# Reordering of the per-turn side jobs and their assignment to the three shared PSUM banks

A Trainium2 kernel in raw Bass, reviewed for correctness before it was run.

## The reference

~~~python
import numpy as np
import jax
import jax.numpy as jnp
def _softmax(x, axis=-1):
    return jax.nn.softmax(x, axis=axis)
def _gelu(x):
    return jax.nn.gelu(x, approximate=True)
def _silu(x):
    return jax.nn.silu(x)
def _sigmoid(x):
    return jax.nn.sigmoid(x)
def _layernorm(x, axis=-1, eps=1e-05):
    m = jnp.mean(x, axis=axis, keepdims=True)
    v = jnp.var(x, axis=axis, keepdims=True)
    return (x - m) / jnp.sqrt(v + eps)
def _scatter_add(tgt, idx, src, axis=0):
    return tgt.at[idx].add(src)
def _segment_sum(src, seg, n):
    return jax.ops.segment_sum(src, seg, n)
kernel_name = 'mk_adj_preln_d2_adj_r2_a4334b'
def setup_inputs(seed: int=0):
    np.random.seed(seed)
    _w = jnp.asarray
    def _rec_inputs():
        import jax
        import jax.numpy as jnp
        _gk = jax.random.key(seed)
        x = -0.0005207 + 1.001 * jax.random.normal(jax.random.fold_in(_gk, 1), (32, 256, 256), jnp.float32)
        _a = jax.random.bernoulli(jax.random.fold_in(_gk, 2), 0.0078125, (32, 256, 256))
        _a = jnp.logical_or(_a, jnp.swapaxes(_a, -1, -2))
        _a = jnp.logical_or(_a, jnp.eye(256, dtype=bool))
        adj = _a
        return (x, adj)
    x, adj = _rec_inputs()
    def _L0_gnn_setup():
        import jax, jax.numpy as jnp
        import numpy as np
        EMB = 256
        HEADS = 8
        HEAD_DIM = 64
        INNER = HEADS * HEAD_DIM
        B, S = (2, 1024)
        SCALE = HEAD_DIM ** (-0.5)
        MIN_SCORE = -1000000000.0
        LN_EPS = 1e-05
        key = jax.random.key(seed)
        ks = jax.random.split(key, 6)
        x = jax.random.normal(ks[0], (B, S, EMB), dtype=jnp.float32)
        graph_mask = jax.random.uniform(ks[1], (B, S, S)) < 0.05
        gamma = jnp.ones((EMB,), jnp.float32)
        beta = jnp.zeros((EMB,), jnp.float32)
        w_qkv = jax.random.normal(ks[2], (3 * INNER, EMB), jnp.float32) * EMB ** (-0.5)
        w_out = jax.random.normal(ks[3], (EMB, INNER), jnp.float32) * INNER ** (-0.5)
        b_out = jnp.zeros((EMB,), jnp.float32)
        return {'x': x, 'graph_mask': graph_mask, 'gamma': gamma, 'beta': beta, 'w_qkv': w_qkv, 'w_out': w_out, 'b_out': b_out}
    _L0_gnn_all = _L0_gnn_setup()
    _L0_gnn_in = {k: v for k, v in _L0_gnn_all.items() if k in ('gamma', 'beta', 'w_qkv', 'w_out', 'b_out')}
    del _L0_gnn_all
    def _L1_gnn_setup():
        import jax, jax.numpy as jnp
        import numpy as np
        QUERY_DIM = 256
        HEADS = 4
        DIM_HEAD = 64
        INNER = HEADS * DIM_HEAD
        B, N = (4, 1024)
        key = jax.random.key(seed)
        ks = jax.random.split(key, 6)
        s = 1.0 / np.sqrt(QUERY_DIM)
        x = jax.random.normal(ks[0], (B, N, QUERY_DIM), dtype=jnp.float32)
        adjacency_mask = jax.random.randint(ks[1], (B, N, N), 0, 2) > 0
        Wq = jax.random.normal(ks[2], (QUERY_DIM, INNER), dtype=jnp.float32) * s
        Wk = jax.random.normal(ks[3], (QUERY_DIM, INNER), dtype=jnp.float32) * s
        Wv = jax.random.normal(ks[4], (QUERY_DIM, INNER), dtype=jnp.float32) * s
        Wo = jax.random.normal(ks[5], (INNER, QUERY_DIM), dtype=jnp.float32) * (1.0 / np.sqrt(INNER))
        bo = jnp.zeros((QUERY_DIM,), dtype=jnp.float32)
        return {'x': x, 'adjacency_mask': adjacency_mask, 'Wq': Wq, 'Wk': Wk, 'Wv': Wv, 'Wo': Wo, 'bo': bo}
    _L1_gnn_all = _L1_gnn_setup()
    _L1_gnn_in = {k: v for k, v in _L1_gnn_all.items() if k in ('Wq', 'Wk', 'Wv', 'Wo', 'bo')}
    del _L1_gnn_all
    return {'x': x, 'adj': adj, 'L0_gnn_gamma': _L0_gnn_in['gamma'], 'L0_gnn_beta': _L0_gnn_in['beta'], 'L0_gnn_w_qkv': _L0_gnn_in['w_qkv'], 'L0_gnn_w_out': _L0_gnn_in['w_out'], 'L0_gnn_b_out': _L0_gnn_in['b_out'], 'L1_gnn_Wq': _L1_gnn_in['Wq'], 'L1_gnn_Wk': _L1_gnn_in['Wk'], 'L1_gnn_Wv': _L1_gnn_in['Wv'], 'L1_gnn_Wo': _L1_gnn_in['Wo'], 'L1_gnn_bo': _L1_gnn_in['bo']}
def reference(x, adj, L0_gnn_gamma, L0_gnn_beta, L0_gnn_w_qkv, L0_gnn_w_out, L0_gnn_b_out, L1_gnn_Wq, L1_gnn_Wk, L1_gnn_Wv, L1_gnn_Wo, L1_gnn_bo):
    import jax
    import jax.numpy as jnp
    def _L0_gnn_ref(x, graph_mask, gamma, beta, w_qkv, w_out, b_out):
        import jax, jax.numpy as jnp
        import numpy as np
        EMB = 256
        HEADS = 8
        HEAD_DIM = 64
        INNER = HEADS * HEAD_DIM
        B, S = (2, 1024)
        SCALE = HEAD_DIM ** (-0.5)
        MIN_SCORE = -1000000000.0
        LN_EPS = 1e-05
        bsz, seq_len, _ = x.shape
        mu = jnp.mean(x, axis=-1, keepdims=True)
        var = jnp.mean(jnp.square(x - mu), axis=-1, keepdims=True)
        h = (x - mu) * jax.lax.rsqrt(var + LN_EPS) * gamma + beta
        qkv = h @ w_qkv.T
        q, k, v = jnp.split(qkv, 3, axis=-1)
        q = q.reshape(bsz, seq_len, HEADS, HEAD_DIM)
        k = k.reshape(bsz, seq_len, HEADS, HEAD_DIM)
        v = v.reshape(bsz, seq_len, HEADS, HEAD_DIM)
        scores = jnp.einsum('bihd,bjhd->bhij', q, k) * SCALE
        eye = jnp.eye(seq_len, dtype=bool)[None]
        mask = graph_mask | eye
        scores = jnp.where(mask[:, None], scores, MIN_SCORE)
        probs = jax.nn.softmax(scores, axis=-1)
        out = jnp.einsum('bhij,bjhd->bihd', probs, v)
        out = out.reshape(bsz, seq_len, INNER)
        return out @ w_out.T + b_out
    def _L1_gnn_ref(x, adjacency_mask, Wq, Wk, Wv, Wo, bo):
        import jax, jax.numpy as jnp
        import numpy as np
        QUERY_DIM = 256
        HEADS = 4
        DIM_HEAD = 64
        INNER = HEADS * DIM_HEAD
        B, N = (4, 1024)
        scale = DIM_HEAD ** (-0.5)
        def split_heads(t):
            b, n, _ = t.shape
            return t.reshape(b, n, HEADS, DIM_HEAD).transpose(0, 2, 1, 3)
        q = split_heads(x @ Wq)
        k = split_heads(x @ Wk)
        v = split_heads(x @ Wv)
        sim = jnp.einsum('bhid,bhjd->bhij', q, k) * scale
        neg = -jnp.finfo(sim.dtype).max
        sim = jnp.where(adjacency_mask[:, None, :, :], sim, neg)
        attn = jax.nn.softmax(sim, axis=-1)
        out = jnp.einsum('bhij,bhjd->bhid', attn, v)
        out = out.transpose(0, 2, 1, 3).reshape(x.shape[0], x.shape[1], INNER)
        return out @ Wo + bo
    h = jnp.maximum(_layernorm(x, axis=-1), 0.0)
    x = x + _L0_gnn_ref(h, adj, L0_gnn_gamma, L0_gnn_beta, L0_gnn_w_qkv, L0_gnn_w_out, L0_gnn_b_out)
    h = jnp.maximum(_layernorm(x, axis=-1), 0.0)
    x = x + _L1_gnn_ref(h, adj, L1_gnn_Wq, L1_gnn_Wk, L1_gnn_Wv, L1_gnn_Wo, L1_gnn_bo)
    return x
_drawn_inputs = setup_inputs
def setup_inputs(seed=0):
    import zlib
    import numpy as np
    out = dict(_drawn_inputs(seed))
    spreads = {'L0_gnn_gamma': (1.0, 0.2),
     'L0_gnn_beta': (0.0, 0.1),
     'L0_gnn_b_out': (0.0, 0.1),
     'L1_gnn_bo': (0.0, 0.1)}
    factors = {}
    for name, (base, spread) in spreads.items():
        noise = np.random.default_rng([zlib.crc32(name.encode()), seed]).standard_normal(out[name].shape)
        drawn = base * np.exp(spread * noise) if base else spread * noise
        out[name] = jnp.asarray(drawn.astype(out[name].dtype))
    for name, factor in factors.items():
        out[name] = (out[name] * factor).astype(out[name].dtype)
    return out
~~~

## The kernel before

This version passed the check below.

Parts that the change does not touch are left out, as marked.

~~~python
from contextlib import ExitStack
import concourse.bass as bass
from concourse import mybir
ALU = mybir.AluOpType
ACT = mybir.ActivationFunctionType
F32 = mybir.dt.float32
F32R = mybir.dt.float32r
BF16 = mybir.dt.bfloat16
U8 = mybir.dt.uint8
P = 128
HEAD = 64
PAIR = 2 * HEAD
EPS = 1e-5
MASKED = -3.0e38
LOWEST = -3.4e38
def graph_attention(nc, x, adj, w0, wo0, w1, wo1, gamma, beta, bias0, bias1, out):
    G, N, D = x.shape
    T = N // P
    K = D // P
    assert T == 2 and K == 2
    INNER0 = w0.shape[1] // 3
    INNER1 = w1.shape[1] // 3
    PAIRS0 = INNER0 // PAIR
    PAIRS1 = INNER1 // PAIR
    STEPS = PAIRS0 + PAIRS1
    SCALE = HEAD ** -0.5
    FIRST_TURN, LAST_TURN = -2, G + 1
    FULL_FIRST, FULL_LAST = 3, G - 4
    LOOPS = (FULL_LAST - FULL_FIRST + 1) // 2
    def exists(g):
        return 0 <= g < G
    def clamp(g):
        return min(max(g, 0), G)
    def step_exists(n, s):
        return exists(n) if s < PAIRS0 else exists(n - 1)
    def pairs_before(n, s):
        return (PAIRS0 * clamp(n) + PAIRS1 * clamp(n - 1) + (min(s, PAIRS0) if exists(n) else 0)
                + (max(s - PAIRS0, 0) if exists(n - 1) else 0))
    JOBS = {
        ("qk0", 0): (0, 1), ("qk0", 1): (1, 1), ("turn1", 0): (2, -1), ("out1", 0): (0, -2),
        ("qk1", 0): (1, -1), ("qk0", 2): (2, 1), ("v1", 0): (0, -1), ("qk0", 3): (1, 1),
        ("qk1", 1): (2, -1), ("turn0", 0): (0, 2), ("v0", 0): (1, 1), ("v0", 1): (0, 1), ("out0", 0): (2, 0),
    }
    EARLY = [[("qk0", 0)], [("turn1", 0), ("out1", 0)], [("qk0", 2)], [("qk0", 3)],
             [("turn0", 0), ("v0", 0)], [("out0", 0)]]
    LATE = [[("qk0", 1)], [("qk1", 0)], [("v1", 0)], [("qk1", 1)], [("v0", 1)], []]
    assert [j for s in range(STEPS) for j in EARLY[s] + LATE[s]] == list(JOBS)
    BANKS = 3
    SPLIT = ("qk0", "qk1", "turn0", "turn1")
    def job_exists(n, job):
        return exists(n + JOBS[job][1])
    def bank_jobs_before(n, job):
        bank, total = JOBS[job][0], 0
        for other, (b, shift) in JOBS.items():
            if b == bank:
                total += clamp(n + shift)
        for other in JOBS:
            if other == job:
                return total
            if JOBS[other][0] == bank and job_exists(n, other):
                total += 1
    def bank_jobs_through(n, job):
        return bank_jobs_before(n, job) + job_exists(n, job)
    def splits_before(n, job):
        total = sum(clamp(n + shift) for (name, _), (_, shift) in JOBS.items() if name in SPLIT)
        for other in JOBS:
            if other == job:
                return total
            if other[0] in SPLIT and job_exists(n, other):
                total += 1
    class Turn:
        def __init__(self, first, register=None):
            self.first, self.register = first, register
        def graph(self, shift):
            g = self.first + shift
            return g if self.register is None else self.register * 2 + g
        def rows(self, array, shift):
            g = self.first + shift
            return array[g] if self.register is None else array[g:][self.register * 2]
        def has(self, shift):
            return exists(self.first + shift)
    def after(turn, f):
        a = f(turn.first)
        if turn.register is None:
            return a
        assert a > 0
        per_pass = f(turn.first + 2) - a
        for m in range(turn.first, FULL_LAST - 1, 2):
            assert f(m + 2) - f(m) == per_pass
        return turn.register * per_pass + a
    def past(turn, f):
        if turn.register is None and f(turn.first) <= 0:
            return None
        return after(turn, f)
    def graphs(turn, shift):
        return after(turn, lambda n: clamp(n + shift + 1))
    def filled(turn, job):
        return after(turn, lambda n: bank_jobs_before(n, job) + 1)
    def drained(turn, job, later=0):
        return after(turn, lambda n: bank_jobs_through(n - later, job))
    def run(eng, one_turn):
        for n in range(FIRST_TURN, FULL_FIRST):
            one_turn(Turn(n))
        with eng.Fori(0, LOOPS) as i:
            one_turn(Turn(FULL_FIRST, i))
            one_turn(Turn(FULL_FIRST + 1, i))
        for n in range(FULL_LAST + 1, LAST_TURN + 1):
            one_turn(Turn(n))
    x_d = x.rearrange("g (t p) d -> g p t d", p=P)
    adj_d = adj.rearrange("g (t p) m -> g p t m", p=P)
    out_d = out.rearrange("g (t p) d -> g p t d", p=P)
    with ExitStack() as ctx:
        def sb(name, shape, dt=F32):
            return ctx.enter_context(nc.sbuf_tensor(name, shape, dt))
        def bank(name):
            return ctx.enter_context(nc.psum_tensor(name, [P, 512], F32))
        def sem(name):
            return ctx.enter_context(nc.semaphore(name))
        W0, WO0 = 0, K * 3 * INNER0
        W1 = WO0 + PAIRS0 * D
        WO1 = W1 + K * 3 * INNER1
        WEND = WO1 + PAIRS1 * D
        weights = sb("weights", [P, WEND])
        weights_hi = sb("weights_hi", [P, WEND], F32R)
        weights_lo = sb("weights_lo", [P, WEND], F32R)
        def weight_views(tile):
            return (tile[:, W0:WO0].rearrange("p (k c) -> p k c", k=K),
                    tile[:, WO0:W1].rearrange("p (k c) -> p k c", k=PAIRS0),
                    tile[:, W1:WO1].rearrange("p (k c) -> p k c", k=K),
                    tile[:, WO1:WEND].rearrange("p (k c) -> p k c", k=PAIRS1))
        w0_raw, wo0_raw, w1_raw, wo1_raw = weight_views(weights)
        w0_hi, wo0_hi, w1_hi, wo1_hi = weight_views(weights_hi)
        w0_lo, wo0_lo, w1_lo, wo1_lo = weight_views(weights_lo)
        identity = sb("identity", [P, P])
        off_diagonal = sb("off_diagonal", [P, T, N], BF16)
        gamma_col = sb("gamma_col", [P, K])
        beta_col = sb("beta_col", [P, K])
        bias0_rows = sb("bias0_rows", [P, T, D])
        bias1_rows = sb("bias1_rows", [P, T, D])
        minus_half = sb("minus_half", [P, T])
        carrier = sb("carrier", [P, STEPS + 3])
        x_in = sb("x_in", [P, T, D])
        relu_x = sb("relu_x", [P, T, D])
        h0 = sb("h0", [P, T, D])
        x_mid = sb("x_mid", [P, T, D])
        h1 = sb("h1", [P, T, D])
        stats = sb("stats", [P, 3, T, 6])
        moments = sb("moments", [P, 3, T, 2])
        eps_term = sb("eps_term", [P, 4, T])
        eps_tile = sb("eps_tile", [P, T])
        ln_scale = sb("ln_scale", [P, 2, T])
        x_again = sb("x_again", [P, T, D])
        residual0 = sb("residual0", [P, T, D])
        residual1 = sb("residual1", [P, T, D])
        y = sb("y", [P, T, D])
        adj0 = sb("adj0", [P, T, N], U8)
        adj1 = sb("adj1", [P, T, N], U8)
        mask_new = sb("mask_new", [P, T, N], BF16)
        mask0 = sb("mask0", [P, T, N], BF16)
        mask1 = sb("mask1", [P, T, N], BF16)
        h0T = sb("h0T", [P, K, N])
        h0T_hi = sb("h0T_hi", [P, 2, K, N], F32R)
        h0T_lo = sb("h0T_lo", [P, 2, K, N], F32R)
        h1T_hi = sb("h1T_hi", [P, K, N], F32R)
        h1T_lo = sb("h1T_lo", [P, K, N], F32R)
        qk0_hi = sb("qk0_hi", [P, 2, PAIRS0, 2 * N], F32R)
        qk0_lo = sb("qk0_lo", [P, 2, PAIRS0, 2 * N], F32R)
        qk1_hi = sb("qk1_hi", [P, PAIRS1, 2 * N], F32R)
        qk1_lo = sb("qk1_lo", [P, PAIRS1, 2 * N], F32R)
        values0 = sb("values0", [P, 2, T, INNER0])
        values1 = sb("values1", [P, T, INNER1])
        masked = sb("masked", [P, 2, 2, T, N])
        maxima = sb("maxima", [P, 2, 2, T])
        shift = sb("shift", [P, 2, 2, T])
        probs = sb("probs", [P, 2, 2, T, N])
        sums = sb("sums", [P, 2, 2, T])
        inverse = sb("inverse", [P, 2, 2, T])
        probsT = sb("probsT", [P, 2, 2, T, N])
        attn0_hi = sb("attn0_hi", [P, PAIRS0, N], F32R)
        attn0_lo = sb("attn0_lo", [P, PAIRS0, N], F32R)
        attn1_hi = sb("attn1_hi", [P, PAIRS1, N], F32R)
        attn1_lo = sb("attn1_lo", [P, PAIRS1, N], F32R)
        scores = [bank("scores_even"), bank("scores_odd")]
        turned = [bank("turned_even"), bank("turned_odd")]
        attended = bank("attended")
        jobs = [bank(f"jobs{b}") for b in range(BANKS)]
        w_loaded = [sem(f"w_loaded{c}") for c in range(4)]
        small_loaded = sem("small_loaded")
        x_loaded = sem("x_loaded")
        x_again_loaded = sem("x_again_loaded")
        adj0_loaded = sem("adj0_loaded")
        adj1_loaded = sem("adj1_loaded")
        y_stored = sem("y_stored")
        cleared = sem("cleared")
        constants = sem("constants")
        w_high = sem("w_high")
        w_low = sem("w_low")
        x_stats = sem("x_stats")
        x_moments = sem("x_moments")
        relu_written = sem("relu_written")
        relu_stats = sem("relu_stats")
        relu_moments = sem("relu_moments")
        eps0_written = sem("eps0_written")
        eps_squared_written = sem("eps_squared_written")
        var0_written = sem("var0_written")
        scale0_written = sem("scale0_written")
        h0_written = sem("h0_written")
        mid_stats = sem("mid_stats")
        mid_moments = sem("mid_moments")
        eps1_written = sem("eps1_written")
        scale1_written = sem("scale1_written")
        h1_written = sem("h1_written")
        residual0_written = sem("residual0_written")
        residual1_written = sem("residual1_written")
        mask_new_written = sem("mask_new_written")
        mask0_written = sem("mask0_written")
        mask1_written = sem("mask1_written")
        h0T_low = sem("h0T_low")
        high_written = sem("high_written")
        job_done = [sem(f"job_done{b}") for b in range(BANKS)]
        job_drained = [sem(f"job_drained{b}") for b in range(BANKS)]
        scores_done = sem("scores_done")
        scores_taken = sem("scores_taken")
        maxima_written = sem("maxima_written")
        shift_written = sem("shift_written")
        exps_written = sem("exps_written")
        inverse_written = sem("inverse_written")
        probs_written = sem("probs_written")
        turned_done = sem("turned_done")
        probsT_written = sem("probsT_written")
        attended_done = sem("attended_done")
        attn_high = sem("attn_high")
        attn_low = sem("attn_low")
        block = ctx.enter_context(nc.Block())
        def step_before(n, s):
            return (n, s - 1) if s else (n - 1, STEPS - 1)
        def has_step(turn, s):
            return step_exists(turn.first, s)
        def has_step_before(turn, s):
            return step_exists(*step_before(turn.first, s))
        @block.sync
        def _(sp):
            def load_weights():
                for c, (tile, source) in enumerate(((w0_raw, w0), (wo0_raw, wo0), (w1_raw, w1), (wo1_raw, wo1))):
                    sp.dma_start(tile, source.rearrange("(k p) c -> p k c", p=P)).then_inc(w_loaded[c], 16)
            def one_turn(turn):
# ... lines 247 to 258 left out
                if turn.has(-2):
                    sp.wait_ge(job_drained[JOBS["out1", 0][0]], drained(turn, ("out1", 0)))
                    sp.dma_start(turn.rows(out_d, -2), y[:, :, :]).then_inc(y_stored, 16)
            run(sp, one_turn)
            sp.wait_ge(y_stored, 16 * G)
        @block.gpsimd
        def _(pool):
# ... lines 266 to 302 left out
            def one_turn(turn):
                for s in range(STEPS):
                    if s == 0 and turn.has(-1):
                        scale1(turn)
                    if s == 2 and turn.has(-1):
                        old = past(turn, lambda n: bank_jobs_through(n, ("out1", 0)))
                        if old is not None:
                            pool.wait_ge(job_drained[JOBS["out1", 0][0]], old)
                        pool.wait_ge(job_drained[JOBS["out0", 0][0]], drained(turn, ("out0", 0), later=1))
                        pool.tensor_tensor(residual1[:, :, :], x_mid[:, :, :], bias1_rows[:, :, :],
                                           ALU.add).then_inc(residual1_written, 1)
                    if s == 3 and turn.has(0):
                        pool.wait_ge(x_again_loaded, 16 * graphs(turn, 0))
                        old = past(turn, lambda n: bank_jobs_through(n - 1, ("out0", 0)))
                        if old is not None:
                            pool.wait_ge(job_drained[JOBS["out0", 0][0]], old)
                        pool.tensor_tensor(residual0[:, :, :], x_again[:, :, :], bias0_rows[:, :, :],
                                           ALU.add).then_inc(residual0_written, 1)
# ... lines 321 to 327 left out
        def _(act):
# ... lines 329 to 357 left out
            def job(turn, j):
# ... lines 359 to 361 left out
                if not turn.has(g_shift):
                    return
                if name == "qk0":
                    act.wait_ge(job_done[b], filled(turn, j))
                    act.activation(qk0_hi[:, even, p, :], jobs[b][:, :], ACT.Copy).then_inc(high_written, 1)
                elif name == "qk1":
                    act.wait_ge(job_done[b], filled(turn, j))
                    act.activation(qk1_hi[:, p, :], jobs[b][:, :], ACT.Copy).then_inc(high_written, 1)
                elif name == "turn1":
                    act.wait_ge(job_done[b], filled(turn, j))
                    act.activation(h1T_hi[:, :, :], jobs[b][:, :].rearrange("p (k n) -> p k n", k=K),
                                   ACT.Relu).then_inc(high_written, 1)
                elif name == "turn0":
                    act.wait_ge(job_drained[b], drained(turn, j))
                    act.activation(h0T_hi[:, even, :, :], h0T[:, :, :], ACT.Copy).then_inc(high_written, 1)
                elif name == "v0":
                    act.wait_ge(job_done[b], filled(turn, j))
                    act.activation(values0[:, even, p, :], jobs[b][:, :], ACT.Copy)\
                       .then_inc(job_drained[b], 1)
                elif name == "v1":
                    act.wait_ge(job_done[b], filled(turn, j))
                    act.activation(values1[:, :, :], jobs[b][:, :].rearrange("p (t c) -> p t c", t=T),
                                   ACT.Copy).then_inc(job_drained[b], 1)
            def one_turn(turn):
# ... lines 386 to 395 left out
                for s in range(STEPS):
                    if has_step_before(turn, s):
                        copy_turned(turn, s)
                    if has_step(turn, s):
                        exps(turn, s, 0)
                    for j in EARLY[s]:
                        job(turn, j)
                    if has_step(turn, s):
                        exps(turn, s, 1)
                    if has_step_before(turn, s):
                        attended_high(turn, s)
                    for j in LATE[s]:
                        job(turn, j)
            run(act, one_turn)
        @block.vector
        def _(dve):
# ... lines 412 to 492 left out
            def norm1_moments(turn):
                dve.wait_ge(job_drained[JOBS["out0", 0][0]], drained(turn, ("out0", 0), later=1))
                find_moments(x_mid, 2, mid_stats, mid_moments, turn, -1)
            def norm1_apply(turn):
# ... lines 497 to 501 left out
            def job(turn, j):
# ... lines 503 to 505 left out
                if not turn.has(g_shift):
                    return
                if name == "qk0":
                    dve.wait_ge(high_written, after(turn, lambda n: splits_before(n, j) + 1))
                    dve.tensor_tensor(qk0_lo[:, even, p, :], jobs[b][:, :], qk0_hi[:, even, p, :].bitcast(F32),
                                      ALU.subtract).then_inc(job_drained[b], 1)
                elif name == "qk1":
                    dve.wait_ge(high_written, after(turn, lambda n: splits_before(n, j) + 1))
                    dve.tensor_tensor(qk1_lo[:, p, :], jobs[b][:, :], qk1_hi[:, p, :].bitcast(F32),
                                      ALU.subtract).then_inc(job_drained[b], 1)
                elif name == "turn1":
                    dve.wait_ge(high_written, after(turn, lambda n: splits_before(n, j) + 1))
                    dve.scalar_tensor_tensor(out=h1T_lo[:, :, :].rearrange("p k n -> p (k n)"), in0=jobs[b][:, :],
                                             scalar=0.0, in1=h1T_hi[:, :, :].rearrange("p k n -> p (k n)").bitcast(F32),
                                             op0=ALU.max, op1=ALU.subtract).then_inc(job_drained[b], 1)
                elif name == "turn0":
                    dve.wait_ge(job_done[b], filled(turn, j))
                    for k in range(K):
                        last = dve.tensor_scalar(h0T[:, k, :], jobs[b][:, k * N:(k + 1) * N], gamma_col[:, k:k + 1],
                                                 beta_col[:, k:k + 1], ALU.mult, ALU.add)
                    last.then_inc(job_drained[b], 1)
                elif name == "out0":
                    dve.wait_ge(job_done[b], filled(turn, j))
                    dve.wait_ge(residual0_written, graphs(turn, 0))
# ... lines 530 to 532 left out
                    dve.tensor_tensor(x_mid[:, :, :], jobs[b][:, :].rearrange("p (t d) -> p t d", t=T),
                                      residual0[:, :, :], ALU.add).then_inc(job_drained[b], 1)
                elif name == "out1":
                    dve.wait_ge(job_done[b], filled(turn, j))
                    dve.wait_ge(residual1_written, graphs(turn, -2))
# ... lines 538 to 542 left out
            def h0_low(turn):
                dve.wait_ge(high_written, after(turn, lambda n: splits_before(n, ("turn0", 0)) + 1))
                even = turn.first % 2
                dve.tensor_tensor(h0T_lo[:, even, :, :], h0T[:, :, :], h0T_hi[:, even, :, :].bitcast(F32),
# ... lines 547 to 558 left out
            def one_turn(turn):
                for s in range(STEPS):
# ... lines 561 to 576 left out
                    if has_step(turn, s):
                        invert(turn, s, 0)
                    for j in EARLY[s]:
                        job(turn, j)
                    if has_step(turn, s):
# ... lines 582 to 584 left out
                    if s == 3 and turn.has(2):
                        norm0_apply(turn)
                    for j in LATE[s]:
                        job(turn, j)
            run(dve, one_turn)
        @block.tensor
        def _(pe):
            def score(turn, s):
                if s < PAIRS0:
                    pe.wait_ge(job_drained[JOBS["qk0", s][0]], drained(turn, ("qk0", s), later=1))
                    hi, lo = qk0_hi[:, turn.first % 2, s, :], qk0_lo[:, turn.first % 2, s, :]
                else:
                    pe.wait_ge(job_drained[JOBS["qk1", s - PAIRS0][0]], drained(turn, ("qk1", s - PAIRS0)))
                    hi, lo = qk1_hi[:, s - PAIRS0, :], qk1_lo[:, s - PAIRS0, :]
                old = past(turn, lambda n: pairs_before(n, s))
# ... lines 600 to 620 left out
            def attend(turn, s):
                k, at = (s - 1) % 2, (s - 1) % STEPS
                n_first = turn.first - (s == 0)
                if at == 0:
                    pe.wait_ge(job_drained[JOBS["v0", 0][0]], drained(turn, ("v0", 0), later=1))
                    pe.wait_ge(job_drained[JOBS["v0", 1][0]], drained(turn, ("v0", 1), later=1))
                if at == PAIRS0:
                    pe.wait_ge(job_drained[JOBS["v1", 0][0]], drained(turn, ("v1", 0)))
                old = past(turn, lambda n: pairs_before(*step_before(n, s)))
                if old is not None:
# ... lines 631 to 652 left out
            def job(turn, j):
# ... lines 654 to 657 left out
                even = (turn.first + g_shift) % 2
                if name in ("qk0", "v0"):
                    if turn.first == -1:
                        pe.wait_ge(w_low, 1)
                    pe.wait_ge(h0T_low, graphs(turn, 1))
                elif name in ("qk1", "v1"):
                    pe.wait_ge(job_drained[JOBS["turn1", 0][0]], drained(turn, ("turn1", 0)))
                elif name == "turn0":
                    pe.wait_ge(h0_written, graphs(turn, 2))
                elif name == "turn1":
                    pe.wait_ge(h1_written, graphs(turn, -1))
                elif name == "out0":
                    if turn.first == 0:
                        pe.wait_ge(w_low, 4)
# ... lines 672 to 675 left out
                if old is not None:
                    pe.wait_ge(job_drained[b], old)
                if name == "qk0":
                    h = parts(h0T_hi, h0T_lo, lambda a, c: a[:, even, c, :])
                    for half in range(2):
                        at = half * INNER0 + p * PAIR
                        last = products(jobs[b][:, half * N:(half + 1) * N],
                                        parts(w0_hi, w0_lo, lambda a, c: a[:, c, at:at + PAIR]), h, K)
                elif name == "qk1":
                    h = parts(h1T_hi, h1T_lo, lambda a, c: a[:, c, :])
                    for half in range(2):
                        at = half * INNER1 + p * PAIR
                        last = products(jobs[b][:, half * N:(half + 1) * N],
                                        parts(w1_hi, w1_lo, lambda a, c: a[:, c, at:at + PAIR]), h, K)
                elif name == "v0":
                    last = products(jobs[b][:, 0:INNER0],
                                    parts(h0T_hi, h0T_lo, lambda a, c: a[:, even, c, p * P:(p + 1) * P]),
                                    parts(w0_hi, w0_lo, lambda a, c: a[:, c, 2 * INNER0:3 * INNER0]), K)
                elif name == "v1":
                    for t in range(T):
                        last = products(jobs[b][:, t * INNER1:(t + 1) * INNER1],
                                        parts(h1T_hi, h1T_lo, lambda a, c: a[:, c, t * P:(t + 1) * P]),
                                        parts(w1_hi, w1_lo, lambda a, c: a[:, c, 2 * INNER1:3 * INNER1]), K)
                elif name == "out0":
                    for t in range(T):
                        last = products(jobs[b][:, t * D:(t + 1) * D],
                                        parts(attn0_hi, attn0_lo, lambda a, c: a[:, c, t * P:(t + 1) * P]),
                                        parts(wo0_hi, wo0_lo, lambda a, c: a[:, c, :]), PAIRS0)
                elif name == "out1":
                    for t in range(T):
                        last = products(jobs[b][:, t * D:(t + 1) * D],
                                        parts(attn1_hi, attn1_lo, lambda a, c: a[:, c, t * P:(t + 1) * P]),
                                        parts(wo1_hi, wo1_lo, lambda a, c: a[:, c, :]), PAIRS1)
                else:
                    h = h0 if name == "turn0" else h1
                    for t in range(T):
                        for k in range(K):
# ... lines 713 to 715 left out
            def one_turn(turn):
                for s in range(STEPS):
                    if has_step(turn, s):
                        score(turn, s)
                    if has_step_before(turn, s):
                        turn_probs(turn, s)
                    for j in EARLY[s]:
                        job(turn, j)
                    if has_step_before(turn, s):
                        attend(turn, s)
                    for j in LATE[s]:
                        job(turn, j)
            pe.wait_ge(constants, 1)
            run(pe, one_turn)
def kernel(x, adj, L0_gnn_gamma, L0_gnn_beta, L0_gnn_w_qkv, L0_gnn_w_out, L0_gnn_b_out,
# ... lines 731 to 735 left out
    D = x.shape[-1]
    arrays = {
# ... lines 738 to 745 left out
        "bias0": np.ascontiguousarray(np.tile(np.asarray(L0_gnn_b_out), (x.shape[1] // P, 1))),
        "bias1": np.ascontiguousarray(np.tile(np.asarray(L1_gnn_bo), (x.shape[1] // P, 1))),
    }
    nc = bacc.Bacc("TRN2", target_bir_lowering=False, num_devices=1)
    args = [nc.dram_tensor(f"in_{name}", a.shape, mybir.dt.from_np(a.dtype), kind="ExternalInput").ap()
            for name, a in arrays.items()]
    args.append(nc.dram_tensor("out_x", x.shape, F32, kind="ExternalOutput").ap())
# ... lines 753 to 756 left out
~~~

## The change

The side jobs of a turn (projections, transposes and output products) share three PSUM banks beside the attention steps. This version moves `("qk0", 2)` ahead of `("qk1", 0)`, puts both `v0` halves before `turn0`, and moves `turn0` to the last step beside `out0`. The banks are reassigned so that neighbouring jobs still fall on different banks. All semaphore targets are recomputed from the `JOBS` table, so the engines follow the new order without further edits.

~~~diff
--- before.py
+++ after.py
@@ -37,14 +37,13 @@
         return (PAIRS0 * clamp(n) + PAIRS1 * clamp(n - 1) + (min(s, PAIRS0) if exists(n) else 0)
                 + (max(s - PAIRS0, 0) if exists(n - 1) else 0))
     JOBS = {
         ("qk0", 0): (0, 1), ("qk0", 1): (1, 1), ("turn1", 0): (2, -1), ("out1", 0): (0, -2),
-        ("qk1", 0): (1, -1), ("qk0", 2): (2, 1), ("v1", 0): (0, -1), ("qk0", 3): (1, 1),
-        ("qk1", 1): (2, -1), ("turn0", 0): (0, 2), ("v0", 0): (1, 1), ("v0", 1): (0, 1), ("out0", 0): (2, 0),
+        ("qk0", 2): (1, 1), ("qk1", 0): (2, -1), ("v1", 0): (0, -1), ("qk0", 3): (1, 1),
+        ("qk1", 1): (2, -1), ("v0", 0): (0, 1), ("v0", 1): (1, 1), ("turn0", 0): (0, 2), ("out0", 0): (2, 0),
     }
-    EARLY = [[("qk0", 0)], [("turn1", 0), ("out1", 0)], [("qk0", 2)], [("qk0", 3)],
-             [("turn0", 0), ("v0", 0)], [("out0", 0)]]
-    LATE = [[("qk0", 1)], [("qk1", 0)], [("v1", 0)], [("qk1", 1)], [("v0", 1)], []]
+    EARLY = [[("qk0", 0)], [("turn1", 0), ("out1", 0)], [("qk1", 0)], [("qk0", 3)], [("v0", 0)], [("turn0", 0), ("out0", 0)]]
+    LATE = [[("qk0", 1)], [("qk0", 2)], [("v1", 0)], [("qk1", 1)], [("v0", 1)], []]
     assert [j for s in range(STEPS) for j in EARLY[s] + LATE[s]] == list(JOBS)
     BANKS = 3
     SPLIT = ("qk0", "qk1", "turn0", "turn1")
     def job_exists(n, job):
~~~

## The check

The check is the build for the chip, then a run in the instruction-level simulator with its race detector on. The run must end, and the outputs must be finite and agree with the reference within bounds. The ways it can end:

A. it passes
B. a data race: two accesses to the same memory (SBUF, PSUM or DRAM) that nothing orders, a PSUM bank conflict among them
C. a semaphore race: a wait that different increments can meet, or an increment or clear that is not ordered with a wait and can change what the wait sees
D. deadlock or hang: instructions wait on each other for ever, whether the build finds the cycle, the simulator stops, or the run times out
E. NaN or inf turns up in an output or on the way
F. wrong values: finite, but they differ from the reference by more than the check allows
G. a read of memory that was never written or still holds another tile's data, or an access out of bounds
H. the build refuses the kernel: no space, an operand or instruction that the hardware rules do not allow, or a check of the builder such as low-precision accumulation
I. the chip stops the program with an error

## The review, before the run

**List and bank order.** `EARLY[s] + LATE[s]`, flattened, gives qk0.0, qk0.1, turn1, out1, qk0.2, qk1.0, v1, qk0.3, qk1.1, v0.0, v0.1, turn0, out0. This equals the new `JOBS` order, so the assert holds.
- A steady turn uses bank 0 five times (qk0.0, out1, v1, v0.0, turn0).
- It uses bank 1 four times (qk0.1, qk0.2, qk0.3, v0.1).
- It uses bank 2 four times (turn1, qk1.0, qk1.1, out0).
- Per-pass increments are constant, so the assert in `after` holds.

**Bank reuse.** The PE waits on `job_drained[b]` before refilling a bank. Drains by ACT (`v0`, `v1`) and DVE (the rest) are therefore serialised on each semaphore. `filled` and `drained` come from the same table. Safe.

**`high_written` order.** ACT issues the split jobs in list order and `splits_before` counts in that order. `turn0` remains the last split of a turn. Safe.

**Data dependences of moved jobs.**
- `qk1.0` (EARLY[2]) follows `turn1` (EARLY[1]), and `score` at s = 4 comes later.
- `qk0.2` and `v0` read graph n+1, whose `h0T_low` belongs to the previous turn.
- `turn0` writes parity n%2 while `v0` reads parity (n+1)%2, so moving `v0` first makes no overlap.
- `values0` is still double buffered, and `attend` waits with `later=1`.
- `out0` keeps bank 2 and its slot. `residual0` and `residual1` use recomputed counts.

**Shapes and numerics.** Each job still fits one 512-column bank. No arithmetic changes.

**Least trusted: `h0_low` on DVE.** It is not in `JOBS`; it is called by hand at a fixed step in `one_turn`. It waits on `high_written` up to `splits_before(n, ("turn0", 0)) + 1`, the ACT copy for `turn0` of the *same* turn. The chain is:
1. DVE `turn0` drains the bank into `h0T` and increments `job_drained[0]`.
2. ACT `turn0` waits on `job_drained[b]`, writes `h0T_hi` and increments `high_written`.
3. DVE `h0_low` runs.

So `h0_low` must come after `turn0` in DVE program order. Before the change `turn0` was in EARLY[4], so a call at the head of step 5 was sufficient. Now `turn0` is in EARLY[5].

The call line is not shown, but the structure nearly fixes it. Between the `EARLY` loop and `if s == 3 and turn.has(2):` there are only three hidden lines. The first is the body of `if has_step(turn, s):`, presumably the second `invert`. The other two fit one guarded call.

That call must almost certainly be the DVE counterpart of `attended_high`. It cannot sit before `EARLY` in the same step: at s = 4 of the old version ACT reaches `attended_high` only after its `turn0`, which waits for DVE's EARLY[4].

This leaves `h0_low` in the sixteen hidden lines at the head of a step. Since the old version passed, that step must be s = 5. The edit has one hunk and does not move the call.

**Tracing turn −2.** Only `turn0` for graph 0 exists.
- DVE runs `norm0_apply` at s = 3, then reaches `h0_low` at the head of s = 5 and waits for `high_written >= 1`.
- PE transposes `h0` and sets `job_done[0]` to 1. In turn −1 it stops at `h0T_low >= 1`.
- ACT in EARLY[5] waits for `job_drained[0] >= 1`.
- That increment is DVE's own `turn0` job in EARLY[5], behind the blocked wait.

No engine can advance. A call at s = 4 after `EARLY` would block the same way. Only a call at s = 5 after the `EARLY` loop would be safe, and the hidden line count leaves little room for it.

**Others.** Races are unlikely because counts are derived and accesses stay guarded. No new instruction form or allocation appears.

Chances: A 0.14, B 0.02, C 0.02, D 0.78, E 0.01, F 0.01, G 0.01, H 0.01, I 0.00.

Forecast: D.

## The result

The version deadlocked.

~~~text
DeadlockException: Deadlock detected!
simulate(): machine quiescent with 13 timeline(s) still parked — deadlock:
  core 0 I-1672: parked on SemWait { wait: SyncWait { sync_type: semaphore, id: 135, ant_name: Some("high_written"), wait_mode: sem_ge_imm, wait_value: Some(1), wait_reg: None }, receive_overhead_ns: 7 }
  core 0 I-1674: parked on DeviceAcquire { device: Engine { engine: DVE, component: WAIT_STAGE }, role: OTHER, parts: DeviceParts { mask: 65535, mode: 0 } }
  core 0 I-1675: parked on DeviceAcquire { device: Engine { engine: DVE, component: WAIT_STAGE }, role: OTHER, parts: DeviceParts { mask: 65535, mode: 0 } }
  core 0 I-1677: parked on DeviceAcquire { device: Engine { engine: DVE, component: WAIT_STAGE }, role: OTHER, parts: DeviceParts { mask: 65535, mode: 0 } }
  core 0 I-1679: parked on DeviceAcquire { device: Engine { engine: DVE, component: WAIT_STAGE }, role: OTHER, parts: DeviceParts { mask: 65535, mode: 0 } }
  core 0 I-1681: parked on DeviceAcquire { device: Engine { engine: DVE, component: WAIT_STAGE }, role: OTHER, parts: DeviceParts { mask: 65535, mode: 0 } }
  core 0 I-174: parked on SemWait { wait: SyncWait { sync_type: semaphore, id: 115, ant_name: Some("x_moments"), wait_mode: sem_ge_imm, wait_value: Some(2), wait_reg: None }, receive_overhead_ns: 35 }
  core 0 I-176: parked on DeviceAcquire { device: Engine { engine: Pool, component: WAIT_STAGE }, role: OTHER, parts: DeviceParts { mask: 65535, mode: 0 } }
  core 0 I-178: parked on DeviceAcquire { device: Engine { engine: Pool, component: WAIT_STAGE }, role: OTHER, parts: DeviceParts { mask: 65535, mode: 0 } }
  core 0 I-3267: parked on SemWait { wait: SyncWait { sync_type: semaphore, id: 134, ant_name: Some("h0T_low"), wait_mode: sem_ge_imm, wait_value: Some(1), wait_reg: None }, receive_overhead_ns: 12 }
  core 0 I-607: parked on SemWait { wait: SyncWait { sync_type: semaphore, id: 139, ant_name: Some("job_drained0"), wait_mode: sem_ge_imm, wait_value: Some(1), wait_reg: None }, receive_overhead_ns: 8 }
  core 0 I-608: parked on DeviceAcquire { device: Engine { engine: Activation, component: WAIT_STAGE }, role: OTHER, parts: DeviceParts { mask: 65535, mode: 0 } }
  core 0 I-60: parked on SemWait { wait: SyncWait { sync_type: semaphore, id: 116, ant_name: Some("relu_written"), wait_mode: sem_ge_imm, wait_value: Some(2), wait_reg: None }, receive_overhead_ns: 0 }
  Core 0: DVE waits for ACT, ACT waits for DVE.
  The program has branches, so an instruction said to be still to come may never run.
[cut]
~~~

## The repair

A later version passed the same check. Against the failing version:

~~~diff
--- before.py
+++ after.py
@@ -33,22 +33,22 @@
         return min(max(g, 0), G)
     def step_exists(n, s):
         return exists(n) if s < PAIRS0 else exists(n - 1)
     def pairs_before(n, s):
         return (PAIRS0 * clamp(n) + PAIRS1 * clamp(n - 1) + (min(s, PAIRS0) if exists(n) else 0)
                 + (max(s - PAIRS0, 0) if exists(n - 1) else 0))
     JOBS = {
         ("qk0", 0): (0, 1), ("qk0", 1): (1, 1), ("turn1", 0): (2, -1), ("out1", 0): (0, -2),
         ("qk0", 2): (1, 1), ("qk1", 0): (2, -1), ("v1", 0): (0, -1), ("qk0", 3): (1, 1),
-        ("qk1", 1): (2, -1), ("v0", 0): (0, 1), ("v0", 1): (1, 1), ("turn0", 0): (0, 2), ("out0", 0): (2, 0),
+        ("qk1", 1): (2, -1), ("v0", 0): (0, 1), ("turn0", 0): (1, 2), ("v0", 1): (0, 1), ("out0", 0): (2, 0),
     }
-    EARLY = [[("qk0", 0)], [("turn1", 0), ("out1", 0)], [("qk1", 0)], [("qk0", 3)], [("v0", 0)], [("turn0", 0), ("out0", 0)]]
-    LATE = [[("qk0", 1)], [("qk0", 2)], [("v1", 0)], [("qk1", 1)], [("v0", 1)], []]
+    EARLY = [[("qk0", 0)], [("turn1", 0), ("out1", 0)], [("qk1", 0)], [("qk0", 3)], [("v0", 0)], [("out0", 0)]]
+    LATE = [[("qk0", 1)], [("qk0", 2)], [("v1", 0)], [("qk1", 1)], [("turn0", 0), ("v0", 1)], []]
     assert [j for s in range(STEPS) for j in EARLY[s] + LATE[s]] == list(JOBS)
     BANKS = 3
     SPLIT = ("qk0", "qk1", "turn0", "turn1")
     def job_exists(n, job):
         return exists(n + JOBS[job][1])
     def bank_jobs_before(n, job):
         bank, total = JOBS[job][0], 0
         for other, (b, shift) in JOBS.items():
             if b == bank:
~~~

## Why

**The fault.** The deadlock comes from where `turn0` now stands in `EARLY`: `[("turn0", 0), ("out0", 0)]` is step 5. DVE also makes a hand-placed call to `h0_low`, which needs the ACT result of the same turn's `turn0`. That call was left where it was.

**The first parked wait.** DVE is parked on `high_written` with value 1. `h0_low` waits for `splits_before(n, ("turn0", 0)) + 1`.
- In turn −2 only graph 0's `turn0` exists among the split jobs, so the value is 0 + 1 = 1.
- In turn −1 the first `qk0` already needs 2, because `clamp(-1 + 2)` counts one `turn0`. The `h0_low` of that turn needs 6.
- The DVE `turn0` job does not wait on `high_written` at all.

So the parked instruction is `h0_low` of turn −2.

**The second parked wait.** `job_drained0` with value 1 is ACT's `act.wait_ge(job_drained[b], drained(turn, j))` for `turn0`. In turn −2 bank 0 has only that job, so the target is 1.

**Code order.** On DVE in turn −2, `h0_low` stands before the `turn0` job, whose last `tensor_scalar` carries `last.then_inc(job_drained[b], 1)`. If it stood after, DVE could have run `turn0`. The PE had already passed its own `turn0`: it is parked on `h0T_low` with value 1, which is `graphs(turn, 1)` of turn −1.

On ACT, the `job_drained0` wait stands before the copy that increments `high_written`. DVE therefore waits for ACT's copy, and ACT waits for a drain queued behind DVE's own wait. The tool says the same: "DVE waits for ACT, ACT waits for DVE."

The PE's wait is a consequence, since `h0_low` is the work that should bring `h0T_low` to 1. The waits on `x_moments` and `relu_written` fit the same stall, but their code lies in left-out lines.

**The repair.** Moving `("turn0", 0)` from `EARLY[5]` to `LATE[4]`, ahead of `v0.1`, removes the cycle. The `JOBS` order follows because the assert demands it.

The repaired version passes with `turn0` in `LATE[4]`. The failing one blocks with it in `EARLY[5]`. No code, printed or left out, stands between DVE's `LATE` loop and the next step, so the unseen call must sit at the head of step 5, within left-out lines 561 to 576.

This is a cure. DVE again drains `turn0`, ACT then copies, and `h0_low` runs after that. No wait statement is edited; ACT's `turn0` wait moves to `job_drained[1]` with the bank.

**What plays no part.** The cycle does not depend on the bank numbers. The repair puts `turn0` on bank 1 and `v0.1` on bank 0, which keeps neighbouring jobs on different banks. Whether the move passes without the bank change was not run. The reordering of `qk0.2` and `qk1.0` and the early `v0.0` survive in the passing version, so they are not at fault.

Moving the `h0_low` call behind `EARLY[5]` should also break the cycle (not run).

## On a chip

Yes, the kernel would hang in its first turn. The overview page of the Trainium skill says each engine runs its own instruction stream and synchronises only through semaphores, and the page "Debugging Trainium Hangs" lists an unsatisfiable set of semaphore waits as a cause of kernel hangs. No chip run is shown.

## The review in hindsight

The forecast was right, and so was the mechanism. The deciding step was noticing that `h0_low` "is not in `JOBS`; it is called by hand at a fixed step in `one_turn`". The review then wrote out the chain DVE drain, ACT copy, `h0_low` and asked which side of `turn0` the call falls on.

Its trace of turn −2 predicted three of the parked waits with their values: `high_written` at 1, `job_drained0` at 1 and the PE on `h0T_low` at 1.

The position of the call was inferred from the count of left-out lines and from the old version having passed. One link was a guess: that the call after `EARLY` "must almost certainly be the DVE counterpart of `attended_high`". The review kept 0.14 for a pass, which was fair with the call line unseen. The run and the repair together now fix the call at the head of step 5.

## What to carry to other kernels

When a schedule table is reordered, look for work that depends on a table entry but is placed by hand outside the table. Targets computed from the table follow the new order, while the hand-placed call stays where it was. For each such call, write down the increment it waits for, find which engine makes it, and check that nothing this increment needs stands later in the caller's own program order. Trace the first turn, where few jobs exist: there a target can be tied to a single instruction.
